# A change to a kernel

A Trainium2 kernel in Tile. Each change is traced through the code before it is run; then its result is given, and at the end why.

## The inputs

The reference program's inputs, by name, type and shape:

~~~text
L0_attn_hidden_states: float32 [4, 1024, 256]
L0_attn_queries: float32 [4, 64, 256]
L0_attn_combiners: float32 [4, 256, 64]
L0_ffn_W1: float32 [8, 256, 1024]
L0_ffn_b1: float32 [8, 1024]
L0_ffn_W2: float32 [8, 1024, 256]
L0_ffn_b2: float32 [8, 256]
L0_ffn_Wr: float32 [256, 8]
L0_ffn_br: float32 [8]
L0_c: float32 [4, 256]
L0_wmod: float32 [256, 1536]
L1_attn_w0: float32 [256, 1024]
L1_attn_w1: float32 [1024, 256]
L1_attn_w2: float32 [256, 1024]
L1_ffn_router_w: float32 [8, 256]
L1_ffn_expert_weights: float32 [8, 256, 256]
L1_c: float32 [4, 256]
L1_wmod: float32 [256, 1536]
~~~

## The kernel

This version passes the check below. Parts that the changes do not touch are left out, as marked.

~~~python
from contextlib import ExitStack
import concourse.bass as bass
import concourse.tile as tile
from concourse import mybir
from concourse.masks import make_identity
from concourse._compat import with_exitstack
F32 = mybir.dt.float32
F16 = mybir.dt.float16
I32 = mybir.dt.int32
AF = mybir.ActivationFunctionType
ALU = mybir.AluOpType
AX = mybir.AxisListType
EngineType = mybir.EngineType
ORDERED = {EngineType.PE, EngineType.Activation, EngineType.DVE, EngineType.Pool}
PSUM = bass.MemoryType.PSUM
DRAM = bass.MemoryType.DRAM
P = 128
B, S, D = 4, 1024, 256
NC = S // P
KD = D // P
E = 8
H = 1024
KH = H // P
LR = 0.001
EPS = 1e-5
NEVER = float(1 << 20)
LATE = 11
SPARE = 3
# ... lines 29 to 34 stand in the diff
class Plan:
    LATENCY, PATIENCE, GRACE = 0.12, 0.4, 0.3
    def __init__(self, rings=(), **room):
        self.room, self.rings, self.pieces = room, rings, []
    def slot(self, kind):
        return [kind, 0, False]
    def __call__(self, engine, us, do, after=(), holds=(), rank=0.0, at=0.0, lag=0.0):
        for slot in holds:
            slot[1] += 1
        self.pieces.append((engine, us, do, tuple(after), tuple(holds), rank, at, lag))
        return len(self.pieces) - 1
    def run(self):
        room = dict(self.room)
        ring = {kind: [] for kind in self.rings}
        begun, ended, free, held = {}, {}, {}, []
        left = sorted(range(len(self.pieces)), key=lambda i: (self.pieces[i][5], i))
        t = 0.0
        while left:
            for entry in sorted(held):
                if entry[0] <= t:
                    held.remove(entry)
                    slot = self.pieces[entry[1]][4][entry[2]]
                    slot[1] -= 1
                    if not slot[1] and slot[0] in ring:
                        slots = ring[slot[0]]
                        while slots and not slots[0][1]:
                            slots.pop(0)
                            room[slot[0]] += 1
                    elif not slot[1]:
                        room[slot[0]] += 1
            later, soon = [], {}
            for i in list(left):
                engine, us, _, after, holds, rank, at, lag = self.pieces[i]
# ... lines 68 to 76 left out
                if max(ready, free.get(engine, 0.0)) > t:
                    later.append(max(ready, free.get(engine, 0.0)))
# ... lines 79 to 85 left out
                if any(
                    r + self.GRACE < t + us and q + self.PATIENCE < rank
                    for r, q in soon.get(engine, ())
# ... lines 89 to 117 left out
def adaln_d2_kernel(
    ctx: ExitStack,
# ... lines 120 to 137 left out
):
    nc = tc.nc
    const = ctx.enter_context(tc.tile_pool(name="const", bufs=1))
    small = ctx.enter_context(tc.tile_pool(name="small", bufs=2))
    dram = ctx.enter_context(tc.tile_pool(name="dram", bufs=1, space=DRAM))
    poolW = tc.tile_pool(name="poolW", bufs=1, side="right")
    pw = poolW.__enter__()
    ps_1 = ctx.enter_context(tc.tile_pool(name="ps_1", bufs=3, space=PSUM))
    ps_2 = ctx.enter_context(tc.tile_pool(name="ps_2", bufs=2, space=PSUM))
    ps_m = ctx.enter_context(tc.tile_pool(name="ps_m", bufs=3, space=PSUM))
    def psum(pool, shape, name):
        tag = {id(ps_1): "p1", id(ps_2): "p2", id(ps_m): "pm"}[id(pool)]
# ... lines 150 to 165 left out
    poolA = tc.tile_pool(name="poolA", bufs=2)
    pa = poolA.__enter__()
# ... lines 168 to 181 left out
    busy16 = pa.tile([P, 4 * P], F16, name="busy16", bufs=1)
# ... lines 183 to 205 left out
    xgbuf = [pw.tile([P, DX], F32, name=f"xg_{i}") for i in range(4)]
    ident = const.tile([P, P], F32, name="ident")
    make_identity(nc, ident)
# ... lines 209 to 213 left out
    ones16 = const.tile([P, P], F16, name="ones16")
    nc.gpsimd.memset(ones16, 1.0)
    upto16 = const.tile([P, P], F16, name="upto16")
    past16 = const.tile([P, P], F16, name="past16")
# ... lines 218 to 227 left out
    def iota(name, pattern, shape, base=0, mult=0, mask=None, pool=const):
        i = pa.tile(shape, I32, name=f"{name}_i", bufs=1)
# ... lines 230 to 238 left out
    count16 = const.tile([P, P], F16, name="count16")
# ... lines 240 to 242 left out
    same16 = const.tile([P, P], F16, name="same16")
    nc.vector.tensor_scalar(same16, same, 0.0, None, ALU.is_equal)
    below16 = const.tile([P, P], F16, name="below16")
# ... lines 246 to 270 left out
    def gate_of(dst, src, scratch):
        shape = [src.shape[0], src.shape[1]]
        sign = scratch.tile(shape, F32, tag="g_sign", name="g_sign", bufs=1)
        nc.vector.tensor_scalar(sign, src, 0.0, 2.0, ALU.is_ge, ALU.mult)
        size = scratch.tile(shape, F32, tag="g_size", name="g_size", bufs=1)
# ... lines 276 to 296 left out
    class Pairs:
        def __init__(self, pool, scratch, name, n):
# ... lines 299 to 302 left out
            self.halves = n // self.part
            self.K = self.part * E
            self.one = t([P, 2, n, E], F16, "one")
# ... lines 306 to 308 left out
            self.slot = t([P, 2, n], I32, "slot")
# ... lines 310 to 314 left out
            self.row = t([P, self.J], I32, "row")
            self.wrow = t([P, self.J], I32, "wrow")
            self.start = t([P, E], F32, "start")
            self.more = t([P, self.halves, P + 1], F16, "more")
            nc.vector.memset(self.more[:, :, P : P + 1], 1.0)
            self.limit = t([P, self.halves, self.J], F32, "limit")
            self.nth = t([P, self.J], F32, "nth")
            self.both = t([P, n + 1, E], F16, "both")
            nc.vector.memset(self.both[:, 0, :], 0.0)
            self.pairs = t([P, self.halves, P], F16, "pairs")
            self.base = t([P, self.halves], F32, "base", scratch)
        def route(self, scratch, logits, bias, at, k, step=1):
# ... lines 327 to 329 left out
            def t(tag):
                return scratch.tile(shape, F32, tag=f"r{k}_{tag}", name=f"r_{tag}", bufs=2)
# ... lines 332 to 337 left out
            for i in range(2):
                m = self.best[:, i, cut]
                nc.vector.tensor_reduce(m, left, AX.X, ALU.max)
                hit = t("hit")
                nc.vector.tensor_tensor(
                    hit, left, m.unsqueeze(2).to_broadcast(shape), ALU.is_equal
                )
                nc.vector.tensor_tensor(
                    hit, hit, rank.unsqueeze(1).to_broadcast(shape), ALU.mult
# ... lines 347 to 349 left out
                else:
                    first = scratch.tile(
                        [P, k], F32, tag=f"r{k}_first", name="r_first", bufs=2
                    )
                nc.vector.tensor_reduce(first, hit, AX.X, ALU.max)
                nc.vector.tensor_tensor(
                    one[:, i, :, :], hit, first.unsqueeze(2).to_broadcast(shape), ALU.is_equal
# ... lines 357 to 365 left out
        def turn(self, pool, h):
            at = h * self.part
            mine = self.both[:, at + 1 : at + self.part + 1, :]
            pt = psum(pool, [self.K, 2, P], "pm_turn")
            nc.tensor.matmul(pt[:, 1, :], lhsT=mine, rhs=ones16, start=True, stop=True)
            nc.tensor.matmul(pt[:, 0, :], lhsT=mine, rhs=upto16, start=True, stop=False)
            nc.tensor.matmul(
                pt[:, 0, :],
# ... lines 374 to 378 left out
            return pt
        def turned(self, pt, h):
            nc.scalar.copy(self.pairs[: self.K, h, :], pt[:, 1, :])
            nc.scalar.copy(self.more[: self.K, h, :P], pt[:, 0, :])
        def bases(self, pool):
            K = self.K
            pt = psum(pool, [K, self.halves], "pm_bases")
            for h in range(self.halves):
                for q in range(h + 1):
                    nc.tensor.matmul(
                        pt[:, h : h + 1],
# ... lines 390 to 394 left out
            return pt
        def based(self, pt):
            nc.scalar.copy(self.base[: self.K], pt)
        def ranks(self, pool):
            K, part = self.K, self.part
            pr = psum(pool, [P, self.n, E], "pm_rank")
            for h in range(self.halves):
# ... lines 402 to 418 left out
        def places(self, scratch, pr):
            n = self.n
            r = scratch.tile([P, 2 * n, E], F32, tag="g_mine", name="r_r", bufs=1)
# ... lines 422 to 426 left out
        def total(self, pool):
            self.pt = psum(pool, [P, E], "pm_total")
            for h in range(self.halves):
                nc.tensor.matmul(
                    self.pt,
# ... lines 432 to 434 left out
                    stop=(h == self.halves - 1),
                )
        def staged(self, pool, scratch):
            def t(shape, what):
                return pool.tile(shape, F32, name=f"{self.name}_{what}", bufs=1)
            self.again = scratch.tile([P, 2, E + 1], F32, name="g_again", bufs=1)
            nc.gpsimd.memset(self.again, 1.0)
            nc.gpsimd.memset(self.again[:, :, 0:1], 0.0)
            self.blocks = scratch.tile([P, 2, E + 1], F32, name="g_blocks2", bufs=1)
            nc.gpsimd.memset(self.blocks, 0.0)
            R = 2 * E
            self.runs = scratch.tile([P, R + 1], F32, name="g_runs", bufs=1)
# ... lines 447 to 450 left out
            self.filled = pool.tile([P, 1], I32, name=f"{self.name}_filled", bufs=1)
            self.which = scratch.tile([P, R], F32, name="g_which", bufs=1)
            self.others = scratch.tile([P, 1], F32, name="g_others", bufs=1)
# ... lines 454 to 458 left out
        def total_staged(self, pool):
            self.pt = psum(pool, [P, 2, E], "pm_total")
            nc.tensor.matmul(
                self.pt[:, 0, :],
# ... lines 463 to 467 left out
            for h in range(self.halves):
                nc.tensor.matmul(
                    self.pt[:, 1, :],
# ... lines 471 to 473 left out
                    stop=(h == self.halves - 1),
                )
        def begin(self):
            K = self.K
# ... lines 478 to 481 left out
        def close_staged(self, scratch):
            J, blocks, runs, origin, up1 = self.J, self.blocks, self.runs, self.origin, self.up1
            begin2 = float(J - LATE)
            def t(shape, what, dt=F32):
                return scratch.tile(shape, dt, tag=f"g_{what}", name=f"g_{what}", bufs=1)
            whole = t([P, 2, E], "whole", I32)
            nc.vector.tensor_scalar(
                whole, self.pt, float(P - 1), float(P), ALU.add, ALU.max
            )
            blocks_i = t([P, 2, E], "blocks_i", I32)
# ... lines 492 to 532 left out
            nc.vector.tensor_tensor(
                diagonal,
                ident[:, :J].unsqueeze(1).to_broadcast([P, 2, J]),
# ... lines 536 to 540 left out
        def close(self, scratch):
            J = self.J
            def t(shape, what, dt=F32):
                return scratch.tile(shape, dt, tag=f"g_{what}", name=f"g_{what}", bufs=1)
            whole = t([P, E], "whole", I32)
            nc.vector.tensor_scalar(whole, self.pt, float(P - 1), None, ALU.add)
            blocks_i = t([P, E], "blocks_i", I32)
# ... lines 548 to 563 left out
            for i in range(2):
                nc.vector.tensor_scalar(
                    diagonal[:, i, :], ident[:, :J], of_p[:, i : i + 1], None, ALU.mult
# ... lines 567 to 571 left out
        def limits(self, scratch):
            J, pb, K = self.J, self.pb, self.K
            def t(what):
                return scratch.tile([P, J], F32, tag=f"g_{what}", name=f"g_{what}", bufs=1)
# ... lines 576 to 582 left out
                other, turn, -float(P), other, ALU.mult, ALU.add
            )
            shape = [K, self.halves, J]
            nc.vector.tensor_tensor(
                self.limit[:K],
                other[:K].unsqueeze(1).to_broadcast(shape),
                self.base[:K].unsqueeze(2).to_broadcast(shape),
                ALU.add,
            )
            nc.vector.tensor_scalar(self.nth, turn, float(P), lane, ALU.mult, ALU.add)
        def list_weights(self, scratch):
            J, pb = self.J, self.pb
            def t(shape, what, dt=F32):
                return scratch.tile(shape, dt, tag=f"g_{what}", name=f"g_{what}", bufs=1)
            expert = t([P, J + 2], "expert")
            nc.vector.memset(expert[:, :2], float(E - 1))
            nc.vector.tensor_copy(expert[:, 2:], pb[:, 0, :])
            wrow = t([P, J], "wrow")
            nc.vector.tensor_scalar(
                wrow, expert[:, 2:], float(P), lane, ALU.mult, ALU.add
            )
            same = t([P, J], "same")
            nc.vector.tensor_tensor(same, expert[:, 2:], expert[:, :J], ALU.is_equal)
            nc.vector.scalar_tensor_tensor(
                self.wrow, same, NEVER, wrow, ALU.mult, ALU.add
            )
            nc.vector.tensor_scalar(
                self.code, self.pb[:, 0, :], -1.0, float(E), ALU.mult, ALU.add
            )
        def list_experts(self):
            nc.vector.tensor_scalar(
                self.wrow, self.pb[:, 0, :], float(KD * D), None, ALU.mult
# ... lines 615 to 621 stand in the diff
                    reached[: self.K, h, :],
                    count16[: self.K],
                    self.limit[: self.K, h, j : j + 1],
                    None,
                    ALU.is_ge,
                )
            return reached
        def look(self, pool, reached):
            pc = psum(pool, [P, P + 1], "pm_counts")
            for h in range(self.halves):
                nc.tensor.matmul(
                    pc,
                    lhsT=reached[: self.K, h, :],
                    rhs=self.more[: self.K, h, :],
                    start=(h == 0),
                    stop=(h == self.halves - 1),
                )
            return pc
        def find(self, scratch, pc, j):
            passed = scratch.tile([P, P], F16, tag="g_hits", name="g_hits")
            hits = scratch.tile([P, 1], F32, tag="g_count", name="g_count")
            nc.vector.tensor_scalar(
                passed,
                pc[:, :P],
                self.nth[:, j : j + 1],
                -float(P),
                ALU.is_le,
                ALU.add,
                accum_out=hits,
            )
            nc.vector.scalar_tensor_tensor(
                self.row[:, j : j + 1], pc[:, P : P + 1], float(P), hits, ALU.mult, ALU.add
            )
# ... lines 655 to 661 stand in the diff
                self.code[:, j : j + 1],
                xg[:, D + 1 : D + 2],
                ALU.not_equal,
                ALU.add,
            )
            return dest
        def put(self, table, dest, y):
            return plain(
                nc.gpsimd.indirect_dma_start(
                    out=table,
                    out_offset=bass.IndirectOffsetOnAxis(ap=dest, axis=0),
                    in_=y,
                    in_offset=None,
                    bounds_check=2 * self.n * P - 1,
                    oob_is_err=False,
                )
            )
        def weights(self, scratch):
            n = self.n
            def t(shape, what, dt=F32):
                return scratch.tile(shape, dt, tag=f"g_{what}", name=f"g_{what}", bufs=1)
            d = t([P, n], "d")
            nc.vector.tensor_tensor(d, self.best[:, 0, :], self.best[:, 1, :], ALU.subtract)
            nc.scalar.activation(d, d, AF.Tanh, scale=0.5)
            for i, sign in ((0, 0.5), (1, -0.5)):
                nc.vector.tensor_scalar(self.w[:, i, :], d, sign, 0.5, ALU.mult, ALU.add)
        def slots(self, scratch):
            n = self.n
            def t(shape, what, dt=F32):
                return scratch.tile(shape, dt, tag=f"g_{what}", name=f"g_{what}", bufs=1)
            move = t([P, E], "move")
            nc.vector.tensor_scalar(move, self.start, float(P), -1.0, ALU.mult, ALU.add)
# ... lines 694 to 716 left out
        for before in those:
# ... lines 718 to 735 left out
    g0 = Pairs(const, pa, "g0", NC * B)
    g0.staged(const, pa)
    h_rows = dram.tile([B * S + 1, DX], F32, name="h_rows")
    for k in range(KD):
        nc.sync.dma_start(h_rows[B * S :, k * P : (k + 1) * P], ones[:1, :])
    nc.sync.dma_start(h_rows[B * S :, D:], g0.beyond[:1, :])
# ... lines 742 to 753 left out
    def kept_busy(us, after, rank, at=0.0):
# ... lines 755 to 794 left out
    def normalised(b, cs, key, slot, after, rank, at=0.0):
# ... lines 796 to 851 left out
    def to_features(b, g, key, slot, dst, held, shift, scale, after, rank):
        done = []
        for k in range(KD):
            ps = plan.slot("pm")
            def mm(k=k):
                pt = tiles["pt", key, k] = psum(ps_m, [P, 4, P], "pm_t")
                for i in range(4):
                    nc.tensor.transpose(
                        pt[:, i, :], tiles["xn", key][:, i, k * P : (k + 1) * P], ident
                    )
            def out_(k=k):
                nc.scalar.activation(
                    dst()[:, k, :, :],
                    tiles["pt", key, k],
# ... lines 866 to 872 left out
    def to_tokens(key, slot, src, held, after, rank):
        done = []
        for i in range(2):
            ps = plan.slot("pm")
            def mm(i=i):
                pb = tiles["pb", key, i] = psum(ps_m, [P, 2, D], "pm_b")
                for q in range(2):
                    for k in range(KD):
                        nc.tensor.transpose(
                            pb[:, q, k * P : (k + 1) * P], src()[:, k, 2 * i + q, :], ident
# ... lines 883 to 888 left out
    def buffer(key, tag, shape):
        def get():
            if key not in tiles:
                tiles[key] = pa.tile(shape, F32, tag=tag, name=tag, bufs=plan.room[tag])
            return tiles[key]
        return get
# ... lines 895 to 950 left out
        before = [of_batch[b - 2]["t1"]] if b >= 2 else []
# ... lines 952 to 988 left out
        before = of_batch[b - 2]["out"] if b >= 2 else []
# ... lines 990 to 998 left out
    def second_half(b):
# ... lines 1000 to 1056 left out
        for gs in routed:
# ... lines 1058 to 1071 left out
            def mark(k=k, at=at):
                first = at - at % B
                nc.sync.dma_start(
                    h_rows[first * P : (first + k * B) * P, D:].rearrange(
# ... lines 1076 to 1080 left out
            for g in gs:
                back, slot, key = backs[g]
                def store(g=g, key=key):
                    at = 4 * g * B * P
                    nc.sync.dma_start(
                        h_rows[at : at + 4 * B * P, :D].rearrange(
# ... lines 1087 to 1143 left out
        plan(ACT, 0.8, out_, after=[m], holds=[ps], rank=20.0)
# ... lines 1145 to 1156 left out
        after=[m2],
        holds=[ps2],
        rank=-1.6,
    )
    begun = plan(DVE, 0.3, g0.begin, after=[bs], rank=-1.6)
    ps = plan.slot("p1")
    m = plan(PE, 0.4, lambda: g0.across(ps_1), after=[d], holds=[ps], rank=-1.0)
    kept_busy(1.1, [m], 30.0)
    d = plan(DVE, 1.4, lambda: g0.limits(pa), after=[m, bs], holds=[ps], rank=-1.0)
    plan(DVE, 1.2, lambda: g0.list_weights(pa), after=[d], holds=[ps], rank=-0.75)
    for j in range(AHEAD):
        ps = plan.slot("p1")
        def reach(j=j):
            tiles["reached", j] = g0.reach(pa, j)
        def look(j=j):
            tiles["counts", j] = g0.look(ps_1, tiles["reached", j])
        def find(j=j):
            g0.find(pa, tiles["counts", j], j)
        first = -1.0 + 0.1 * j if j else -1.6
        r = plan(DVE, 0.5, reach, after=[d] if j else [begun], rank=first)
        m = plan(PE, 0.25, look, after=[r], holds=[ps], rank=first)
        plan(DVE, 0.6, find, after=[m], holds=[ps], rank=first if j else -0.95)
        if j < AHEAD - 1:
            kept_busy(0.7, [m], 30.0 + j)
    with tc.manual_schedule(engines=ORDERED):
        plan.run()
    poolA.__exit__(None, None, None)
    l1 = ctx.enter_context(tc.tile_pool(name="l1", bufs=1))
    a0 = l1.tile([P, KD, H], F32, name="a0")
    a1 = l1.tile([P, KH, D], F32, name="a1")
    a2 = l1.tile([P, KD, H], F32, name="a2")
    ew = l1.tile([P, E, KD, D], F32, name="ew")
    SHA, SCA, GA, SHB, SCB, GB = range(6)
# ... lines 1190 to 1198 stand in the diff
        p1=3,
        p2=2,
        pm=3,
        yg1=3,
        yg2=5,
        h1=2,
        h2=2,
        hT1=2,
        hT2=2,
        hf=10,
        xg=4,
        xT=3,
        y=3,
        reached=3,
        diff=2,
        step=2,
        ln=3,
        rx=2,
        hid=2,
    )
# ... lines 1219 to 1225 stand in the diff
        )
    def tiny(shape, tag, n=2, dt=F32):
        return home["tiny"].tile(shape, dt, tag=tag, name=tag, bufs=n)
    def combine(key, c, kind, y, g, tile_of, bias, gate, after, rank, at=0.0, stage=None):
        done = []
        for b in range(B):
            s = tile_of(b)
            slot = plan.slot(kind)
            got = []
            for i in range(2):
                def fetch(b=b, s=s, i=i):
                    if i == 0:
                        made[key, c, b] = buf(kind, [P, 2, D])
                    gather(made[key, c, b][:, i, :], y, g.slot[:, i, s : s + 1])
                if y is not None:
                    got.append(
                        plan(
                            POOL,
                            1.28,
                            fetch,
                            after=after,
                            holds=[slot],
                            rank=rank,
                            at=at,
                            lag=1.5,
                        )
                    )
            def load(b=b, s=s):
                t = made[key, c, b] = buf(kind, [P, 2, D])
                y = values_of[g.name][2 * s * P : 2 * (s + 1) * P, :]
                ins = plain(nc.sync.dma_start(t, y.rearrange("(p i) d -> p i d", i=2)))
                if stage is not None:
# ... lines 1258 to 1288 left out
    def normal(key, c, kind, after, mods, rank, parts):
# ... lines 1290 to 1293 left out
        for part in parts:
            n = len(part)
            def stats(b, part=part, n=n):
                if b == part[0]:
                    made["mv", key, part[0]] = tiny([P, n, 2], f"ln_mv{n}", 3)
                mv = made["mv", key, part[0]]
                st = tiny([P, 6], "ln_st", 3)
                nc.vector.bn_stats(st, x_sb[:, c, b, :])
                nc.vector.bn_aggr(mv[:, b - part[0], :], st)
            def root(part=part, n=n):
                mv = made["mv", key, part[0]]
                v = tiny([P, n], f"ln_v{n}")
                nc.vector.tensor_scalar(v, mv[:, :, 1], EPS, None, ALU.add)
                half = tiny([P, n], f"ln_half{n}", 2, I32)
                nc.vector.tensor_scalar(half, v.bitcast(I32), 1, None, ALU.logical_shift_right)
                guess = tiny([P, n], f"ln_guess{n}", 2, I32)
# ... lines 1310 to 1313 left out
                t = tiny([P, n], f"ln_t{n}")
                for _ in range(3):
                    new = tiny([P, n], f"ln_y{n}" if _ < 2 else f"ln_r{n}", 3)
# ... lines 1317 to 1320 left out
                m = tiny([P, n], f"ln_m{n}", 3)
# ... lines 1322 to 1357 left out
                    after=[r],
                    holds=[slot, lns[part[0]]],
                    rank=rank - 0.04,
                )
                for i in range(2):
                    x = plan(
                        DVE,
                        0.42,
                        lambda b=b, i=i: modulate(b, i),
                        after=[x],
                        holds=[slot],
                        rank=rank - 0.03,
                    )
                hs.append(x)
        ts = []
        for k in range(KD):
            ps = plan.slot("pm")
            def mm(k=k):
                made[key, "pt", k] = psum(ps_m, [P, 4, P], "pm_t")
                for i in range(4):
                    nc.tensor.transpose(
                        made[key, "pt", k][:, i, :],
                        made[*key, "h"][:, i, k * P : (k + 1) * P],
                        ident,
                    )
            def out_(k=k):
                if (*key, "hT") not in made:
                    made[*key, "hT"] = buf(f"hT{kind}", [P, KD, B, P])
                nc.scalar.copy(made[*key, "hT"][:, k, :, :], made[key, "pt", k])
            m = plan(PE, 0.5, mm, after=hs, holds=[ps, slot], rank=rank - 0.03)
            ts.append(plan(ACT, 0.67, out_, after=[m], holds=[ps, slotT], rank=rank - 0.03))
        return slot, slotT, hs, ts
# ... lines 1390 to 1401 stand in the diff
        gather(w2buf[j % 2], W2, g0.wrow[:, j : j + 1], E * P - 1)
    def hidden(j, xT, m4):
        w1 = w1buf[j % 2]
        p1 = psum(ps_1, [P, 4, P], "p1_h")
        for i in range(4):
            m = 4 * m4 + i
            for k in range(KD):
# ... lines 1409 to 1415 stand in the diff
        return p1
    def rectified(j, hid, p1, m4):
        for i in range(4):
            m = 4 * m4 + i
            nc.scalar.activation(
                hid[:, m, :],
                p1[:, i, :],
                AF.Relu,
                bias=w1buf[j % 2][:, KD * H + m : KD * H + m + 1],
            )
    def values(j, hid):
        w2 = w2buf[j % 2]
        p2 = psum(ps_2, [P, D], "p2_y")
        for m in range(KH):
            nc.tensor.matmul(
                p2,
                lhsT=hid[:, m, :],
                rhs=w2[:, m * D : (m + 1) * D],
                start=(m == 0),
                stop=(m == KH - 1),
            )
        return p2
    def biased(j, p2):
# ... lines 1439 to 1445 stand in the diff
        put("g0", dests[j], ys0[j])
    def new_hidden():
        return work.tile([P, KH, P], F32, tag="hid", name="hid")
    loads = []
    for k in range(KD):
        loads += [(a[:, k, :], w[k * P : (k + 1) * P, :]) for a, w in ((a0, fw0), (a2, fw2))]
    for k in range(2):
        cut = slice(4 * k, 4 * k + 4)
        loads.append((a1[:, cut, :], fw1.rearrange("(k p) d -> p k d", p=P)[:, cut, :]))
    loads += [(mods1[i], mod_rows1[:, i, :].partition_broadcast(P)) for i in range(6)]
    loads += [
        (
            ew[:, e : e + 2, :, :].rearrange("p e k o -> p e (k o)"),
            ew_in[e * P : (e + 2) * P, :].rearrange("(e p) f -> p e f", p=P),
        )
        for e in range(0, E, 2)
    ]
    turning, passed = g0.J - LATE, g0.J - SPARE
    def once(j):
        if j in (4, 5):
            gate_of(rows1[:, 3 * j - 10, :], rows1[:, 3 * j - 10, :], work)
        if j == 5:
            nc.sync.dma_start(mod_rows1, rows1)
        if j == 6:
            g0.weights(work)
# ... lines 1471 to 1478 stand in the diff
            weights_in(j + 1)
            if j > 1:
# ... lines 1481 to 1498 stand in the diff
        key = ("b", j)
        last, two = of_block.get(j - 1, {}), of_block.get(j - 2, {})
        at = float(j - turning)
        if j > turning:
            w1 = [
                plan(
                    POOL,
                    1.0,
                    lambda: weights_in(j),
                    after=two.get("rs", []),
                    rank=at - 1.5,
                    lag=4.5,
                )
            ]
        else:
            w1 = []
        w2 = plan(
            POOL,
            1.0,
            lambda: weights_out(j),
            after=two.get("v", []),
            rank=at - 1.5,
            lag=4.5 if j < passed - 2 else 0.0,
        )
        ahead = j + AHEAD
        if ahead < passed:
            look, hit = plan.slot("pm"), plan.slot("reached")
            def reach():
                made[key, "reached"] = g0.reach(work, ahead)
            def count_():
                made[key, "counts"] = g0.look(ps_m, made[key, "reached"])
            r = plan(DVE, 0.5, reach, holds=[hit], after=last.get("r", []), rank=at)
            m = plan(PE, 0.3, count_, after=[r], holds=[hit, look], rank=at + 0.9)
            f = plan(
                DVE,
                0.6,
                lambda: g0.find(work, made[key, "counts"], ahead),
                after=[m],
                holds=[look],
# ... lines 1538 to 1541 left out
        rows = []
        if j + 2 < passed:
            rows = [
                plan(
                    POOL,
                    1.0,
                    lambda: g0.fetch(xgbuf[(j + 2) % 4], h_rows, j + 2),
                    after=[*of_block.get(("row", j + 2), []), *two.get("t", [])],
# ... lines 1550 to 1553 left out
            of_block["rows", j + 2] = rows
        ps, xTs, hids = plan.slot("pm"), plan.slot("xT"), plan.slot("hid")
        def turn():
            made[key, "pt"] = turn_rows(j)
        def turned_():
            made[key, "xT"] = rows_turned(made[key, "pt"])
            aimed(j)
        if j > turning:
            t = plan(PE, 0.27, turn, after=of_block.get(("rows", j), []), holds=[ps], rank=at - 0.6)
            d = plan(DVE, 0.6, turned_, after=[t], holds=[ps, xTs], rank=at - 0.6)
        else:
            made[key, "xT"] = xT
            t = d = plan("BEFORE", 0.0, lambda: None, holds=[xTs], rank=-9.0)
        hs, rs = [d, *w1], []
        for m4 in range(2):
            p1 = plan.slot("p1")
            def mm(m4=m4):
                made[key, "p1", m4] = hidden(j, made[key, "xT"], m4)
# ... lines 1572 to 1578 left out
    def late_values(j, hids, after):
        key = ("b", j)
        at = float(j - turning)
# ... lines 1582 to 1584 left out
        def out_():
            ys0[j] = biased(j, made[key, "p2"])
# ... lines 1587 to 1594 left out
    made[("b", turning - 1), "hid"] = hid
    of_block["kept", turning - 2] = plan(
        POOL, 1.0, lambda: kept(turning - 2), at=0.4, rank=-2.0, lag=2.2
    )
    def expected():
        ordered.close()
        before = [i for i in nc.cur_bb.bb.instructions if i.engine == EngineType.PE][-1]
# ... lines 1602 to 1607 left out
        ordered.enter_context(tc.manual_schedule(engines=ORDERED | {EngineType.SP}))
    hids = plan.slot("hid")
    plan("BEFORE", 0.0, lambda: None, holds=[hids], rank=-9.0)
    of_block[turning - 1] = {}
    for j in range(turning, passed):
        late_block(j)
        if j == turning:
# ... lines 1615 to 1622 left out
    for c in range(FIRST // B):
        sums = combine(
            "c1",
            c,
            "yg1",
# ... lines 1628 to 1632 left out
            [of_block["kept", turning - 2], of_block["kept", turning - 1]],
            50.0 + c,
            stage=turning,
# ... lines 1636 to 1639 left out
    with ExitStack() as ordered:
        ordered.enter_context(tc.manual_schedule(engines=ORDERED | {EngineType.SP}))
        filled = nc.values_load(g0.filled[:1, :1], min_val=0, max_val=g0.J)
        plan.run()
    with tc.If(filled > passed, preferred_fallthrough_block=True, label="late"):
        for j in range(passed, g0.J):
            g0.find(work, g0.look(ps_m, g0.reach(work, j)), j)
            g0.fetch(xgbuf[j % 4], h_rows, j)
        for j in range(passed, g0.J):
            weights_in(j)
            weights_out(j)
            xT = rows_turned(turn_rows(j))
            hid = new_hidden()
            for m4 in range(2):
                rectified(j, hid, hidden(j, xT, m4), m4)
            aimed(j)
            g0.put(y0, dests[j], biased(j, values(j, hid)))
    poolF.__exit__(None, None, None)
    poolW.__exit__(None, None, None)
    late = ctx.enter_context(tc.tile_pool(name="late", bufs=1, side="right"))
    plan = Plan(rings=RINGS, **room1)
    home["tiny"] = late
    decays = {0: ones[:, :1]}
    ew_flat = ew.rearrange("p e k o -> p (e k o)")
    def fast(c, slot, slotT, ts, before):
        key = ("f", c)
        hids = []
        for m in range(KH):
# ... lines 1668 to 1709 left out
        for b in range(B):
# ... lines 1711 to 1713 left out
            for half in range(2):
                def mm(b=b, half=half):
                    if half == 0:
                        made[key, "p2", b] = psum(ps_2, [P, D], "p2_f")
                    for m in range(4 * half, 4 * half + 4):
                        nc.tensor.matmul(
# ... lines 1720 to 1723 left out
                            stop=(m == KH - 1),
# ... lines 1725 to 1736 left out
            def diff(b=b):
                t = made[key, "diff", b] = tiny([P, D], "diff")
# ... lines 1739 to 1746 left out
            def square(b=b):
                if b == 0:
                    made[key, "loss"] = tiny([P, B], "loss")
# ... lines 1750 to 1753 left out
            def step(b=b):
                t = tiny([P, D], "step")
# ... lines 1756 to 1766 left out
            squares.append(plan(ACT, 0.6, square, after=[d], holds=[df], rank=rank - 0.6))
# ... lines 1768 to 1774 left out
        def total():
            made[key, "pl"] = psum(ps_m, [P, B], "pm_loss")
# ... lines 1777 to 1779 left out
        def shrink():
            f = tiny([P, 1], "f")
            nc.vector.tensor_reduce(f, made[key, "pl"], AX.X, ALU.add)
            nc.vector.tensor_scalar(f, f, -LR / float(B * P * D), 1.0, ALU.mult, ALU.add)
            decays[c + 1] = tiny([P, 1], "decay", 3)
# ... lines 1785 to 1788 left out
    def routed(g, c, at, slotT, ts, rank):
# ... lines 1790 to 1792 left out
        for half in range(2):
            def mm(half=half):
                if half == 0:
                    made[key, "pl"] = psum(ps_m, [P, B, ROUTER], "pm_l")
# ... lines 1797 to 1810 left out
        def exponents():
            x = made[key, "x"] = tiny([P, B, E + 1], "rx")
# ... lines 1813 to 1832 left out
    def shares(g, c, at, vb, x, rank):
        key = ("m", c)
        def do():
            x = made[key, "x"]
            down = tiny([P, B, E + 1], "rdown")
# ... lines 1838 to 1840 left out
            p = tiny([P, 2, B], "rp")
# ... lines 1842 to 1846 left out
            total = tiny([P, B], "rtotal")
# ... lines 1848 to 1857 left out
        return plan(DVE, 2.2, do, after=[x[0]], holds=[x[1]], rank=rank)
    def moved(us, after, rank, holds=(), lag=1.2):
        return plan("DMA", us, lambda: None, after=after, holds=holds, rank=rank, lag=lag)
    def closed(g, after, rank):
        key = g.name
        ps = plan.slot("pm")
        def turn():
            made[key, "turn"] = g.turn(ps_m, 0)
        def bases():
            made[key, "bases"] = g.bases(ps_m)
        def ranks():
            made[key, "ranks"] = g.ranks(ps_m)
# ... lines 1870 to 1874 left out
        m = plan(PE, 0.15, lambda: g.total(ps_m), after=[t], holds=[ps], rank=rank)
# ... lines 1876 to 1882 left out
        m = plan(PE, 0.4, lambda: g.across(ps_m), after=[d], holds=[ps], rank=rank)
# ... lines 1884 to 1897 left out
    def block(g, j, rows, y, lists, experts, stored, rank):
        key = (g.name, j)
        look = plan.slot("pm")
        def reach():
            made[key, "reached"] = g.reach(late, j)
        def count_():
            made[key, "counts"] = g.look(ps_m, made[key, "reached"])
        hit = plan.slot("reached")
        r = plan(DVE, 0.28, reach, after=[lists], holds=[hit], rank=rank - 0.4)
        m = plan(PE, 0.15, count_, after=[r], holds=[look, hit], rank=rank - 0.4)
        f = plan(
            DVE,
            0.6,
            lambda: g.find(late, made[key, "counts"], j),
            after=[m],
            holds=[look],
            rank=rank - 0.4,
        )
        xg, ps, xTs = plan.slot("xg"), plan.slot("pm"), plan.slot("xT")
        def fetch():
            made[key, "xg"] = buf("xg", [P, D])
            g.fetch(made[key, "xg"], rows, j)
        def turn():
# ... lines 1921 to 1923 left out
            pt = made[key, "pt"] = psum(ps_m, [P, KD, P], "pm_x")
            for k in range(KD):
                nc.tensor.transpose(
                    pt[:, k, :], made[key, "xg"][:, k * P : (k + 1) * P], ident
                )
        def turned_():
            made[key, "xT"] = buf("xT", [P, KD, P])
            nc.scalar.copy(made[key, "xT"], made[key, "pt"])
        f = plan(POOL, 1.28, fetch, after=[f, *stored], holds=[xg], rank=rank - 0.3)
# ... lines 1933 to 1936 left out
        def mm():
            made[key, "p2"] = psum(ps_2, [P, D], "p2_e")
            for k in range(KD):
                nc.tensor.matmul(
                    made[key, "p2"],
                    lhsT=made[key, "xT"][:, k, :],
# ... lines 1943 to 1955 left out
    def dense(c, slotT, ts, d, x, rank):
        key = ("d", c)
        g = last_pairs
        vb = tiny([P, B], "d_vb", 1)
        x = shares(g, c, 0, vb, x, rank)
        def spread_w():
            w = made[key, "w"] = tiny([P, B, E], "d_w", 1)
            v = tiny([P, B, E], "d_v", 1)
# ... lines 1964 to 1972 left out
        for b in range(B):
            last, st = [], plan.slot("step")
            for j in range(E // 2):
# ... lines 1976 to 1986 left out
                def out_(b=b, j=j):
                    if j == 0:
                        made[key, "sum", b] = tiny([P, D], "step")
# ... lines 1990 to 2033 left out
    for g, rows in zip(groups, rows_of):
        for k in range(KD):
            nc.sync.dma_start(rows[g.n * P :, k * P : (k + 1) * P], ones[:1, :])
    for c in range(NC):
        if c in firsts:
            slot, slotT, ts = plan.slot("h1"), plan.slot("hT1"), []
            plan("BEFORE", 0.0, lambda: None, holds=[slot, slotT], rank=-9.0)
        else:
            sums = combine(
                "c1",
                c,
                "yg1",
# ... lines 2046 to 2092 left out
                    base + span * j / g.J,
                )
                for j in range(g.J)
            ]
            for q in range(first, c + 1):
                done = combine(
                    "c2",
                    q,
                    "yg2",
                    y_of[which],
                    g,
                    lambda b, q=q, first=first: (q - first) * B + b,
                    vbs[which],
                    mods1[GB],
                    [*ys, slots],
                    (6.49, 7.89)[which] + 0.2 * (q - first),
                )
                def store(q=q):
                    nc.sync.dma_start(
                        out[:, q * P : (q + 1) * P, :].rearrange("b p d -> p b d"),
                        x_sb[:, q, :, :],
                    )
                plan(SP, 0.1, store, after=done, rank=(6.4, 8.2)[which] + 0.2 * (q - first))
    with tc.manual_schedule(engines=ORDERED | {EngineType.SP}):
        plan.run()
def kernel(**inputs):
    import numpy as np
    import concourse.bacc as bacc
    from concourse.bass_utils import run_bass_kernel_spmd
    g = {k: np.asarray(v) for k, v in inputs.items()}
    def on_partitions(a):
        return a.reshape(-1, P, *a.shape[1:]).swapaxes(0, 1)
# ... lines 2125 to 2131 stand in the diff
            rows(g["L0_ffn_W2"]),
            np.broadcast_to(g["L0_ffn_b2"][:, None, :], (E, P, D)),
        ],
        2,
    )
    arrays = {
        "x": g["L0_attn_hidden_states"],
        "qT": on_partitions(g["L0_attn_queries"].transpose(2, 0, 1)),
        "comb": on_partitions(g["L0_attn_combiners"].transpose(1, 0, 2)),
        "W1": w1.reshape(E * P, -1),
        "W2": w2.reshape(E * P, -1),
        "WrT": on_partitions(g["L0_ffn_Wr"]),
        "br": g["L0_ffn_br"],
        "c0T": on_partitions(g["L0_c"].T),
        "wmod0": g["L0_wmod"],
        "fw0": g["L1_attn_w0"],
        "fw1": g["L1_attn_w1"],
        "fw2": g["L1_attn_w2"],
        "rwT": on_partitions(g["L1_ffn_router_w"].T),
        "ew": rows(g["L1_ffn_expert_weights"]).reshape(E * P, -1),
        "c1T": on_partitions(g["L1_c"].T),
        "wmod1": g["L1_wmod"],
    }
    nc = bacc.Bacc("TRN2", target_bir_lowering=False, num_devices=1)
    given, args = {}, []
    for name, a in arrays.items():
        a = np.ascontiguousarray(a)
        given[f"in_{name}"] = a
        dt = mybir.dt.from_np(a.dtype)
        args.append(nc.dram_tensor(f"in_{name}", a.shape, dt, kind="ExternalInput").ap())
    out = nc.dram_tensor("out_x", (B, S, D), F32, kind="ExternalOutput").ap()
    with tile.TileContext(nc) as tc:
# ... lines 2164 to 2166 left out
~~~

## The check

Each version is built for the chip and then run in the instruction-level simulator with its race detector on. The run must end, and the outputs must be finite and agree with the reference within bounds. A version can fail by a data race, a semaphore race, a deadlock, NaN or inf, wrong values, a read of memory that it has not written, or a refusal by the build. The simulator fills memory that was never written with NaN and refuses most reads of bytes that still belong to an earlier tile. Tile gives a tile its slot at its first write; tiles of one tag take their slots in the order in which the code first writes them, while other ready work may be reordered; a deadlock over slots is found when the kernel is built.

## Change 1, to the kernel above

~~~diff
--- before.py
+++ after.py
@@ -29,6 +29,8 @@
 FIRST = 8
 ROUTER = 64
 AHEAD = 3
+QUAD = 4
+SQ = 32
 DX = D + 2
 W1ROW = KD * H + KH
 W2ROW = KH * D + D
@@ -615,7 +617,7 @@
             )
         def reach(self, scratch, j):
             reached = scratch.tile(
-                [P, self.halves, P], F16, tag="g_reached", name="g_reached", bufs=3
+                [P, self.halves, P], F16, tag="g_reached", name="g_reached", bufs=5
             )
             for h in range(self.halves):
                 nc.vector.tensor_scalar(
@@ -655,7 +657,7 @@
         def fetch(self, dst, rows, j):
             gather(dst, rows, self.row[:, j : j + 1])
         def aim(self, scratch, xg, j):
-            dest = scratch.tile([P, 1], I32, tag="g_dest", name="g_dest", bufs=8)
+            dest = scratch.tile([P, 1], I32, tag="g_dest", name="g_dest", bufs=12)
             nc.vector.scalar_tensor_tensor(
                 dest,
                 xg[:, D : D + 1],
@@ -1190,9 +1192,11 @@
     mods1 = [l1.tile([P, B, D], F32, name=f"mod{i}") for i in range(6)]
     groups = [Pairs(l1, l1, "ga", 4 * B), Pairs(l1, l1, "gb", 3 * B)]
     mod_rows1 = dram.tile([B, 6, D], F32, name="mod_rows1")
-    early = ctx.enter_context(tc.tile_pool(name="early", bufs=1))
+    poolQ = tc.tile_pool(name="poolQ", bufs=2)
+    quads = poolQ.__enter__()
     poolF = tc.tile_pool(name="poolF", bufs=2, side="right")
     work = poolF.__enter__()
+    xgquad = [quads.tile([P, QUAD, DX], F32, name=f"xq_{i}", bufs=1) for i in range(2)]
     y0 = dram.tile([2 * B * S, D], F32, name="y0")
     groups_of["g0"], values_of["g0"] = g0, y0
     room1 = dict(
@@ -1219,7 +1223,7 @@
     RINGS = tuple(room1)
     SP = "SP"
     made = {}
-    home = {"yg1": early, "h1": early, "hT1": early, "tiny": early}
+    home = {}
     def buf(kind, shape):
         return (home[kind] if kind in home else late).tile(
             shape, F32, tag=kind, name=kind, bufs=room1[kind]
@@ -1390,12 +1394,35 @@
     def turn_rows(j):
         pt = psum(ps_m, [P, KD, P], "pm_x")
         for k in range(KD):
-            nc.tensor.transpose(pt[:, k, :], xgbuf[j % 4][:, k * P : (k + 1) * P], ident)
+            nc.tensor.transpose(pt[:, k, :], xgbuf[j % 4][:, k:D:KD], ident)
         return pt
     def rows_turned(pt):
         xT = work.tile([P, KD, P], F32, tag="xT", name="xT", bufs=3)
         nc.vector.tensor_copy(xT, pt)
-        return xT
+        return [xT[:, k, :] for k in range(KD)]
+    def in_quads(j):
+        return QUAD <= j < turning
+    def rows_of_block(j):
+        if in_quads(j):
+            return xgquad[j // QUAD % 2][:, j % QUAD, :]
+        return xgbuf[j % 4]
+    def quad_turned(j):
+        rows = xgquad[j // QUAD % 2]
+        square = quads.tile([P, P // SQ, KD, QUAD, SQ], F32, tag="square", name="square", bufs=1)
+        for k in range(KD):
+            nc.vector.transpose(
+                square[:, :, k, :, :].rearrange("p m b s -> p b m s"),
+                rows[:, :, k:D:KD].rearrange("p b (m f) -> p b m f", f=SQ),
+            )
+        xT = quads.tile([P, P // SQ, KD, QUAD, SQ], F32, tag="xTq", name="xTq")
+        for q in range(P // SQ):
+            for m in range(P // SQ):
+                nc.sync.dma_start(
+                    xT[m * SQ : (m + 1) * SQ, q, :, :, :], square[q * SQ : (q + 1) * SQ, m, :, :, :]
+                )
+        for b in range(QUAD):
+            turned_quads[j + b] = [xT[:, :, k, b, :] for k in range(KD)]
+            dests[j + b] = g0.aim(work, rows[:, b, :], j + b)
     def weights_in(j):
         gather(w1buf[j % 2], W1, g0.wrow[:, j : j + 1], E * P - 1)
     def weights_out(j):
@@ -1409,7 +1436,7 @@
                 nc.tensor.matmul(
                     p1[:, i, :],
                     lhsT=w1[:, k * H + m * P : k * H + (m + 1) * P],
-                    rhs=xT[:, k, :],
+                    rhs=xT[k],
                     start=(k == 0),
                     stop=(k == KD - 1),
                 )
@@ -1439,7 +1466,7 @@
         y = work.tile([P, D], F32, tag="y", name="y", bufs=3)
         nc.vector.tensor_tensor(y, p2, w2buf[j % 2][:, KH * D :], ALU.add)
         return y
-    dests, ys0 = {}, {}
+    dests, ys0, turned_quads = {}, {}, {}
     def aimed(j):
         dests[j] = g0.aim(work, xgbuf[j % 4], j)
     def kept(j):
@@ -1471,8 +1498,10 @@
         if 8 <= j < 8 + len(loads):
             nc.sync.dma_start(*loads[j - 8])
     with tc.manual_schedule(engines=ORDERED | {EngineType.SP}):
+        looks = {0: range(3, 8), 1: (8, 9), 2: (10, 11), 3: (12,)}
+        fetches = {0: (2,), 1: range(3, 8), 2: (8,), 3: (9, 10), 4: (11,)}
         for j in range(2):
-            g0.fetch(xgbuf[j], h_rows, j)
+            g0.fetch(rows_of_block(j), h_rows, j)
         xT, hid = rows_turned(turn_rows(0)), None
         aimed(0)
         for j in range(turning):
@@ -1481,18 +1510,31 @@
                 kept(j - 2)
             if j:
                 weights_out(j)
-            g0.fetch(xgbuf[(j + 2) % 4], h_rows, j + 2)
-            reached = g0.reach(work, j + AHEAD)
+            for r in fetches.get(j, (j + 7,)):
+                if r < turning + 2:
+                    g0.fetch(rows_of_block(r), h_rows, r)
+            sought = [r for r in looks.get(j, (j + 9,)) if r < turning + AHEAD]
+            reached = [g0.reach(work, r) for r in sought]
+            quad = QUAD if j == 2 else j + 3
+            if quad % QUAD == 0 and in_quads(quad) and j > 1:
+                quad_turned(quad)
             new = new_hidden()
             for m4 in range(2):
                 rectified(j, new, hidden(j, xT, m4), m4)
-            xT = rows_turned(turn_rows(j + 1))
-            aimed(j + 1)
-            g0.find(work, g0.look(ps_m, reached), j + AHEAD)
+            if in_quads(j + 1):
+                xT = turned_quads.pop(j + 1)
+            else:
+                xT = rows_turned(turn_rows(j + 1))
+                aimed(j + 1)
+            for r, hit in zip(sought, reached):
+                g0.find(work, g0.look(ps_m, hit), r)
             if j:
                 ys0[j - 1] = biased(j - 1, values(j - 1, hid))
             hid = new
             once(j)
+    poolQ.__exit__(None, None, None)
+    early = ctx.enter_context(tc.tile_pool(name="early", bufs=1))
+    home.update(yg1=early, h1=early, hT1=early, tiny=early)
     plan = Plan(rings=RINGS, **room1)
     of_block = {}
     def late_block(j):
@@ -2125,7 +2167,7 @@
     def rows(a):
         return a.reshape(E, -1, P, a.shape[2]).swapaxes(1, 2).reshape(E, P, -1)
     w1 = np.concatenate(
-        [rows(g["L0_ffn_W1"]), g["L0_ffn_b1"].reshape(E, KH, P).swapaxes(1, 2)], 2
+        [g["L0_ffn_W1"].reshape(E, P, -1), g["L0_ffn_b1"].reshape(E, KH, P).swapaxes(1, 2)], 2
     )
     w2 = np.concatenate(
         [
~~~

### Trace

1. Hunks in order.
 - QUAD=4 and SQ=32 are new constants.
 - `g_reached` goes from 3 to 5 bufs and `g_dest` from 8 to 12.
 - `early` moves to after the loop. `poolQ` (left side, bufs=2) opens in its place with `xgquad`, 2 × [P,4,DX].
 - `home` starts empty.
 - `turn_rows` takes columns `k:D:KD`, and `rows_turned` returns a list.
 - `in_quads`, `rows_of_block` and `quad_turned` are new, with tiles `square` (bufs=1) and `xTq` (bufs=2).
 - `hidden` uses `xT[k]`.
 - `turned_quads` is new. The loop gets `looks` and `fetches` tables.
 - `poolQ` exits, then `early` opens and fills `home`.
 - The host W1 layout changes.

2. Feature order: does W1 still match x? `turn_rows` gives, for k, partition p = feature 2p+k. The host `reshape(E, P, -1)` puts features 2p and 2p+1 in row p, at columns 0..H-1 and H..2H-1. `hidden` reads `k*H + m*P`, which is feature 2p+k. The bias columns stay at KD*H. The late blocks and the If body also go through `turn_rows`, so every printed user of w1buf agrees. The ffn expert path of the second layer has its own `xT` and does not read W1.

3. The square transposes. Input `rows[:, :, k:D:KD]` is [P,4,128], viewed p b m f with m=4, f=32. Output is `square[:, :, k]`, viewed p b m s. In each 32×32 block, square[32q+f, m, k, b, s] = rows[32q+s, b, 2(32m+f)+k]. The copy sends `square[q*SQ..., m]` to `xT[m*SQ..., q]`, so xT[32m+f, q, k, b, s] is token 32q+s, feature index 32m+f. For q=3, m=1: partitions 96..127 go to 32..63, tokens 96..127, features 32..63 of k. Correct. The Trainium skill's VectorE page says the DVE transpose is in 32×32 blocks only, SBUF to SBUF. The 16 copies assemble the full 128×128 from those, and all 16 (q,m) pairs are covered. All of square and all of xT are written: both k and all b are inside each copy.

4. Operand legality. The rhs `xT[:, :, k, b, :]` is [P,4,32], step 256 elements between groups, 128 columns in all; the output `p1[:, i, :]` has 128. Counts agree, partition stays dim 0, and the output is inside one bank. Whether the builder demands equal rank is not printed, so a small risk remains. The DVE access patterns have three free dims on each side, start at partition 0 and are fp32. The copies use partition slices at dim 0 on both sides with a contiguous 256-element tail, so no later dim steps partitions.

5. Is each row list found before its fetch? Up front 0..2 are found. `looks`: j=0 finds 3..7, j=1 finds 8,9, j=2 finds 10,11, j=3 finds 12, then j+9. Fetches: j=0 takes 2; j=1 takes 3..7 (found at 0); j=2 takes 8 (1); j=3 takes 9,10 (1,2); j=4 takes 11 (2); j=5 takes 12 (3); j=6 takes 13 (found at 4); j=30 takes 37 (found at 28). No block is skipped: 11 at j=4, 12 at j=5, onward. The find upper limit is turning+2, and the late part begins at j+AHEAD = turning+3. The fetch limit is turning+1, and `late_block` starts at turning+2. No gap.

6. Are quad rows there when turned? j=2: quad=4, blocks 4..7 fetched at j=1. j=5: quad=8, blocks 8..11 fetched at 2,3,3,4. j=9: quad=12, fetched at 5..8. At j=1, j+3=4, but `j > 1` bars it. The definition of J is left out. 32 tiles give 64 blocks plus up to 7 partial ones, so J=71 and turning=60 is likely. Then j=53 turns 56..59 (fetched 49..52), and j=57 gives 60, barred. Were turning 61, quad 60 would read three stale but written slots whose results are replaced by `aimed`; that would be harmless too.

7. Is a quad buffer overwritten too early? Buffer 1 holds 4..7, turned and aimed at j=2; block 12 lands there at j=5. Buffer 0 holds 8..11, turned at j=5; block 16 lands at j=9. All are tracked tiles, so the gather waits for the DVE reads. xgbuf holds 0..3 and later 60,61; 60 goes to slot 0, last read at the start of the loop.

8. xTq slots: quad 4 is made at j=2, quad 8 at j=5, and quad 12 at j=9 takes quad 4's slot. Block 7's `hidden` was written at j=7, before that. `pop(j + 1)` at j=3 takes 4, at j=7 takes 8: present. `square` with one slot: quad 8's transposes wait for quad 4's copies, which depend only on the slot of xTq and on DVE. SP is in order; the `once` loads behind the copies need nothing that closes a ring.

9. `g_dest`: at j=5, `kept(3)` is before `quad_turned(8)`, which adds 8..11 while 4..7 live: 8 of 12. At j=2 tiles run 0,1,2,4..7, then 3; eight in all. Reusing a slot waits on a put three or more blocks earlier. At the late part 58 and 59 live plus new ones, under 12.

10. `g_reached` at j=0 holds five tiles, 3..7, all made before the first `look`: bufs=5 fits exactly, so no DVE stall there. Would 3 have locked? That is no longer the case. `look` and `find` alternate in the text; the fourth `look` waits for the first `find` in pm's 3 slots, and the finds do not wait on later PE work. No cycle.

11. Pool against DVE: at j=1 Pool fetches 3..7 after DVE's finds of j=0, whose inputs are block 1's turn and the counts. At j=2 DVE's transposes wait on those fetches, while Pool's `kept(0)` waits on DVE of j=1. Each wait points to earlier text, so no ring forms.

12. Space. quads: 2×4128 + 4096 + 2×4096 = 20544 B. `early` at least: yg1 3×2048, hT1 2×4096, h1 2×4096 = 22528 B. The two are never open together, so exchanging them does not make the left side grow. poolF and poolA gain about 1 KiB each for `g_reached` (halves=2 would give 512 B a tile); their totals are not printed. Pool order: poolQ is left, poolF right, and poolQ is the top of the left at its exit. `home` is filled before the plan; `once` uses only `work`.

13. `dests[j + b]` reads `rows[:, b, :]` columns D and D+1, fetched with the row since DX = D+2. The gather in `fetch` passes no bound.

14. Weighing: no fault found. The riskiest new access is the matmul reading `xT[:, :, k, b, :]`, written by the 16 copies; `for q in range(P // SQ)` with `for m in range(P // SQ)` closes it, as every partition and column gets written. What remains is builder strictness on the 3-D rhs or transpose views, and unseen space. A pass is forecast.

Verdict before the run: it passes the check (chance of passing: 79 in 100).

### Result

The version passed the check.

## Why change 1 passed

A near version read memory that it had not written, or went out of bounds:

~~~text
RuntimeError: Attempt to read data for sbuf tensor g0_row_190 (id: 57) accessed memory that's uninitialized
~~~

From that version to this one (the hunks that bear on the fault; 4 others are left out):

~~~diff
--- before.py
+++ after.py
@@ -1501,6 +1499,6 @@
             nc.sync.dma_start(*loads[j - 8])
     with tc.manual_schedule(engines=ORDERED | {EngineType.SP}):
-        looks = {0: (3, 4, 5), 1: (6, 7), 2: (8, 9), 3: (10, 11)}
-        fetches = {0: (2, 3), 1: (4, 5), 2: (6, 7), 3: (8, 9), 4: (10,), 5: (11,)}
+        looks = {0: range(3, 8), 1: (8, 9), 2: (10, 11), 3: (12,)}
+        fetches = {0: (2,), 1: range(3, 8), 2: (8,), 3: (9, 10), 4: (11,)}
         for j in range(2):
             g0.fetch(rows_of_block(j), h_rows, j)
@@ -1513,11 +1511,11 @@
             if j:
                 weights_out(j)
-            for r in fetches.get(j, (j + 6,)):
+            for r in fetches.get(j, (j + 7,)):
                 if r < turning + 2:
                     g0.fetch(rows_of_block(r), h_rows, r)
-            sought = [r for r in looks.get(j, (j + 8,)) if r < turning + AHEAD]
+            sought = [r for r in looks.get(j, (j + 9,)) if r < turning + AHEAD]
             reached = [g0.reach(work, r) for r in sought]
-            quad = QUAD if j == QUAD - 1 else j + 2
-            if quad % QUAD == 0 and in_quads(quad) and j >= QUAD - 1:
+            quad = QUAD if j == 2 else j + 3
+            if quad % QUAD == 0 and in_quads(quad) and j > 1:
                 quad_turned(quad)
             new = new_hidden()
~~~

The tightest place is the hand-written start-up order: a gather may not use a row list before `find` has written it. Inside each trip of the loop, `g0.fetch(rows_of_block(r), h_rows, r)` comes before `g0.find(work, g0.look(ps_m, hit), r)`. A block found in trip j can therefore be fetched in trip j+1 at the earliest. Before the loop, `for j in range(AHEAD)` with `AHEAD = 3` finds blocks 0, 1 and 2 only.

The near version had `fetches = {0: (2, 3), ...}` beside `looks = {0: (3, 4, 5), ...}`. In trip 0 it gathered block 3 through `self.row[:, 3:4]`, which the same trip's later `find` had yet to write. The message, uninitialized data in `g0_row_190`, fits this column, though it names only the tile. Recounted, its other fetches, such as 4 and 5 in trip 1 and 12 in trip 6, come after their finds.

The passing version has `0: (2,)` and `1: range(3, 8)`, after trip 0 has found 3 to 7. From there 8 is found in trip 1 and fetched in trip 2, and the steady state finds j+9 and fetches j+7, two trips apart. The deciding rule comes from the code's order and the message: a column must be written before the gather that reads it.

On a chip. No chip run of this version is shown, and a pass in the simulator leaves that open.

The trace in hindsight. Step 5 decided it: it listed which trip finds and which trip fetches each early block, and its pairs recount correctly. It did not name trip 0 with block 3 as the trap, but "j=1 takes 3..7 (found at 0)" closes that risk. One clause of step 11 is false: the finds of j=0 read the counts and `self.nth`, not block 1's turn, which only stands ahead of them in the code; its conclusion is not touched. Steps 6, 7 and 9 rest on a guess at `J`, whose line is left out. Step 12 rests on pool totals that are not printed. The result settles the open doubts in the simulator and the build: the stepped rhs `xT[:, :, k, b, :]`, the per-k `nc.vector.transpose` views, and the space all held.

To carry over. When a prefetch is deepened with hand-written start-up tables, list for each early item the trip that writes its index and the trip that reads it, with the order inside one trip, and compare them item by item.
